# A change to a kernel

A Trainium2 kernel in raw Bass. Each change is traced through the code before it is run; then its result is given, and at the end why.

## The inputs

From the reference program:

~~~python
kernel_name = 'mk_conv_preact_d2_conv_nchw256_r2_e0f8a0'
~~~

The reference program's inputs, by name, type and shape:

~~~text
x: float32 [4, 128, 32, 32]
L0_conv_w_off: float32 [27, 128, 3, 3]
L0_conv_b_off: float32 [27]
L0_conv_weight: float32 [128, 128, 3, 3]
L0_conv_bias: float32 [128]
L0_conv_gamma: float32 [128]
L0_conv_beta: float32 [128]
L1_conv_w1: float32 [128, 128, 3, 3]
L1_conv_gamma1: float32 [128]
L1_conv_beta1: float32 [128]
L1_conv_w2: float32 [128, 128, 3, 3]
L1_conv_gamma2: float32 [128]
L1_conv_beta2: float32 [128]
~~~

## The kernel

This version passes the check below. Parts that the changes do not touch are left out, as marked.

~~~python
from contextlib import ExitStack
import concourse.bass as bass
from concourse import mybir
F32 = mybir.dt.float32
F32R = mybir.dt.float32r
I32 = mybir.dt.int32
ALU = mybir.AluOpType
ACT = mybir.ActivationFunctionType
AX = mybir.AxisListType
B, C, H, W = 4, 128, 32, 32
P = 128
K = 3
TAPS = K * K
HW = H * W
OFFC = 3 * TAPS
GRP = 32
EPS = 1e-5
BIG = 512
# ... lines 19 to 32 left out
WROWS = 8
WGRPS = H // WROWS
SPECULATED = 3
RING = 2
ROWS = H + 2
PW = W + 2
# ... lines 39 to 41 left out
def build(nc, x, w_off, b_off, wd, bias, gamma, beta, w1, g1, be1, w2, g2, be2, out):
# ... lines 43 to 47 left out
    with ExitStack() as ctx:
        def sb(name, shape, dt=F32, of=None):
            return (of or ctx).enter_context(nc.sbuf_tensor(name, shape, dt))
        def sem(name):
            return ctx.enter_context(nc.semaphore(name))
        GN0, GN8, GN1, BN1, BN2 = range(5)
        xs = sb("xs", [P, B, HW])
        xb = sb("xb", [P, B, HW])
        xhi = sb("xhi", [P, RING * ROWS, PW], F32R)
        xlo = sb("xlo", [P, RING * ROWS, PW], F32R)
# ... lines 58 to 60 left out
        q1 = sb("q1", [P, TAPS, P], F32R)
        with ExitStack() as own:
            wscr = sb("wscr", [P, C * TAPS], F32, own)
        q2 = sb("q2", [P, TAPS, P], F32R)
# ... lines 65 to 70 left out
        zpad = sb("zpad", [K * W, 2 * P])
        ident = sb("ident", [P, P])
        g32 = sb("g32", [P, P])
        g16 = sb("g16", [P, P])
# ... lines 75 to 80 stand in the diff
        coli = sb("coli", [P, K * WC], I32)
        rowi = sb("rowi", [P, WR], I32)
        ctab = sb("ctab", [P, K, WC])
        rtab = sb("rtab", [P, WR])
# ... lines 85 to 89 left out
        st = sb("st", [P, 5, 2 * B, 6])
        mv = sb("mv", [P, 5, B, 2])
        nsm = sb("nsm", [P, 5, 10, B])
# ... lines 93 to 120 left out
        r1 = sb("r1", [P, B, HW])
        PS = ctx.enter_context(nc.psum_tensor("PS", [P, 2 * B, BIG], F32))
# ... lines 123 to 127 left out
        Q_PS = PS[:, 2, P:P + K * P]
        FZ_PS = [PS[:, m, 0:P] for m in range(2)]
        FO_PS = [PS[:, 2 + m, 0:P] for m in range(2)]
        x_in = [sem(f"x_in{b}") for b in range(B)]
        woff_in, wd_in, w1_in, w2_in, vec_in, boff_in = (
            sem(n) for n in ("woff_in", "wd_in", "w1_in", "w2_in", "vec_in", "boff_in"))
        gps, consts, dch, pads, zeroed, tabs, tab_ok = (
            sem(n) for n in ("gps", "consts", "dch", "pads", "zeroed", "tabs", "tab_ok"))
        gn_in, gn_mean, gn_dev, gn_msq, gn_var, gn_std, gn_ok = (
            sem(n) for n in ("gn_in", "gn_mean", "gn_dev", "gn_msq", "gn_var", "gn_std", "gn_ok"))
        xhi_ok, xlo_ok, xn_ok = sem("xhi_ok"), sem("xlo_ok"), sem("xn_ok")
        xt_mm, xthi_ok, xtlo_ok, zpad_out = sem("xt_mm"), sem("xthi_ok"), sem("xtlo_ok"), sem("zpad_out")
        xt_out = [sem(f"xt_out{b}") for b in range(B)]
        patch_in = [sem(f"patch_in{i}") for i in range(PATCHES)]
        woff_t, woff_hi, woff_ok = sem("woff_t"), sem("woff_hi"), sem("woff_ok")
        wd_t, wd_hi, wd_ok = sem("wd_t"), sem("wd_hi"), sem("wd_ok")
        off_mm, off_tail, off_sum, off_t = (sem(n) for n in ("off_mm", "off_tail", "off_sum", "off_t"))
        rep_in = [sem(f"rep_in{b}") for b in range(B)]
        mask_ok, far_in, far_t, far_ok = (sem(n) for n in ("mask_ok", "far_in", "far_t", "far_ok"))
        hat_d, hat_a, hat_ok, rowm_ok, vt_ok = (sem(n) for n in ("hat_d", "hat_a", "hat_ok", "rowm_ok", "vt_ok"))
        s_mm, shi_ok, slo_ok = sem("s_mm"), sem("shi_ok"), sem("slo_ok")
        v_mm, vhi_ok, vlo_ok = sem("v_mm"), sem("vhi_ok"), sem("vlo_ok")
        o_mm, y_ok, y_done = sem("o_mm"), sem("y_ok"), sem("y_done")
        tern_fold, tern_ex, tern_in, tern_tr, tern_rd, tern_bc, tern_th, tern_c, tern_b, tern_ok = (
            sem(n) for n in ("tern_fold", "tern_ex", "tern_in", "tern_tr", "tern_rd", "tern_bc", "tern_th",
                             "tern_c", "tern_b", "tern_ok"))
        q_t, q_ok = sem("q_t"), sem("q_ok")
        f_om, f_pos, f_xn, f_xl, f_xw, f_zmm, f_z, f_v, f_s, f_mm, f_y, f_any = (
# ... lines 156 to 167 stand in the diff
        IN_LOOP = [(n, b) for b in range(B - 1) for n in (GN8, GN1) if (n, b) != (GN1, B - 2)]
        def images(n, b):
            return slice(b, B if n == GN0 and b else b + 1)
        def group_sums(n, b):
            at = images(n, b)
            if n == GN0:
                return PS[:, 6, at], PS[:, 6, B + at.start:B + at.stop]
            bank, col = (2, P) if (n, b) in IN_LOOP else (7, 0)
            col += 4 * (2 * b + (n == GN1))
            return PS[:, bank, col:col + 1], PS[:, bank, col + 2:col + 3]
        def scale_of(n, b):
            return nsm[:, n, 8, b:b + 1]
        def shift_of(n, b):
            return nsm[:, n, 9, b:b + 1]
        def inner(img, b):
            r = b % RING * ROWS + 1
            return img[:, r:r + H, 1:1 + W]
        def plain(b):
            return xb[:, b, :]
        def chunk(m, n):
            return m[:, n // 2, (n % 2) * BIG:(n % 2 + 1) * BIG]
        def ychunk(n):
            return plain(n // 2)[:, (n % 2) * BIG:(n % 2 + 1) * BIG]
        def chunk_rows(img, n):
            r = n // 2 % RING * ROWS + 1 + (n % 2) * (H // 2)
            return img[:, r:r + H // 2, 1:1 + W]
        def square(a):
            return a.rearrange("p (h w) -> p h w", w=W)
# ... lines 196 to 227 left out
        PARTS = ((0, 4), (4, TAPS))
# ... lines 229 to 242 left out
        def _(sp):
            for b in range(B):
                sp.dma_start(xs[:, b, :], x_v[:, b, :]).then_inc(x_in[b], 16)
# ... lines 246 to 280 left out
                store_pixels(b)
                replicate(b)
            for n in range(PATCHES, CHUNKS):
# ... lines 284 to 290 stand in the diff
        @block.gpsimd
        def _(pool):
            g = nc.gpsimd
# ... lines 294 to 308 left out
            for img in (xhi, xlo):
                m = img[:, :, :].bitcast(F32)
                by_image = m.rearrange("p (b r) w -> p b r w", b=RING)
# ... lines 312 to 322 left out
            for i, arrived in enumerate((w1_in, w2_in)):
                pool.wait_ge(arrived, 16)
                n = C * TAPS
                for level in range(FOLDS):
                    src = wraw[i] if level == 0 else fold[i]
                    n //= 2
                    g.tensor_tensor(fold[i][:, 0:n], src[:, 0:n], src[:, n:2 * n], ALU.add).then_inc(tern_fold, 1)
                    pool.wait_ge(tern_fold, FOLDS * i + level + 1)
            def distances(n):
# ... lines 332 to 337 left out
                g.tensor_tensor(hat_rows(n).rearrange("p (y x r) -> p y x r", y=K, x=K),
                                om_at(n, 0).unsqueeze(3).to_broadcast([P, K, K, WR]),
                                rtab[:, :].unsqueeze(1).unsqueeze(1).to_broadcast([P, K, K, WR]), ALU.subtract).then_inc(hat_d, 1)
                g.tensor_tensor(hat_cols(n).rearrange("p (y x j) -> p y x j", y=K, x=K),
                                om_at(n, TAPS).unsqueeze(3).to_broadcast([P, K, K, WC]),
                                ctab[:, :, :].unsqueeze(1).to_broadcast([P, K, K, WC]), ALU.subtract).then_inc(hat_d, 1)
            def outer(n):
# ... lines 345 to 350 left out
                g.tensor_tensor(rowm[:, n % 2, :, :].rearrange("p (y x) r -> p y x r", y=K),
                                hat_rows(n).rearrange("p (y x r) -> p y x r", y=K, x=K),
                                om_at(n, 2 * TAPS).unsqueeze(3).to_broadcast([P, K, K, WR]), ALU.mult).then_inc(rowm_ok, 1)
# ... lines 354 to 356 left out
                g.tensor_tensor(vt[:, n % 2, :, :].rearrange("p t (r j) -> p t r j", r=WR),
                                rowm[:, n % 2, :, :].unsqueeze(3).to_broadcast([P, TAPS, WR, WC]),
                                hat_cols(n).rearrange("p (t j) -> p t j", t=TAPS).unsqueeze(2)
                                .to_broadcast([P, TAPS, WR, WC]), ALU.mult).then_inc(vt_ok, 1)
            def add_y(b, h):
                pool.wait_ge(y_norm, b + 1)
                g.tensor_tensor(chunk(xs, 2 * b + h), chunk(xs, 2 * b + h), ychunk(2 * b + h), ALU.add).then_inc(x1_ok, 1)
            for n in range(-5, CHUNKS):
                if 0 <= n + 3 < CHUNKS:
                    outer(n + 3)
                if n + 5 < CHUNKS:
# ... lines 368 to 381 stand in the diff
            pe.wait_ge(consts, 3)
            pe.wait_ge(woff_in, 16)
            v = woff_raw[:, :].rearrange("o (c k) -> o k c", k=TAPS)
            for k in range(TAPS):
                last = t.transpose(PS[:, 0, k * OFFC:(k + 1) * OFFC], v[:, k, :], ident[0:OFFC, 0:OFFC])
            last.then_inc(woff_t, 1)
            def turn_deformable(m):
# ... lines 389 to 391 left out
                for k in range(K * m, K * m + K):
                    last = t.transpose(PS[:, 1 + m, (k % K) * P:(k % K + 1) * P], v[:, k, :], ident[:, :])
                last.then_inc(wd_t, 1)
            def group_mean(n, b):
                pe.wait_ge(gn_in, order(n, b) + 1)
                t.matmul(group_sums(n, b)[0], (g16 if n == GN8 else g32)[:, :], mv[:, n, images(n, b), 0],
                         start=True, stop=True).then_inc(gn_mean, 1)
            def group_square(n, b):
                pe.wait_ge(gn_dev, order(n, b) + 1)
                t.matmul(group_sums(n, b)[1], (g16 if n == GN8 else g32)[:, :], nsm[:, n, 1, images(n, b)],
                         start=True, stop=True).then_inc(gn_msq, 1)
            group_mean(GN0, 0)
            group_square(GN0, 0)
# ... lines 405 to 444 left out
            def sample(n, u):
# ... lines 446 to 454 left out
                hi, lo = (m[:, n % 2, :].rearrange("k (t q w) -> k q t w", t=TAPS, q=4) for m in (shi, slo))
# ... lines 456 to 462 left out
            def combine(b, k, piece):
# ... lines 464 to 469 left out
                for tap in PIECES[piece]:
                    ky, kx = K - 1 - tap // K, tap % K
                    s = (WROWS * k + ky) % 16
                    hi, lo = (m[:, s:s + WROWS, tap, :] for m in (vhi, vlo))
# ... lines 474 to 478 left out
            def far_turn():
                pe.wait_ge(far_in, 1)
                t.transpose(PS[0:1, 2, P:P + GRP], far[:, B:B + 1], ident[0:GRP, 0:GRP]).then_inc(far_t, 1)
# ... lines 482 to 496 left out
            def beside(n):
# ... lines 498 to 509 left out
                for b in range(B - 1):
                    for m, first in ((GN8, CH * (b + 1) + 3), (GN1, CH * (b + 2) + 1)):
# ... lines 512 to 514 left out
                        if (m, b) in IN_LOOP and n == first + 1:
                            group_square(m, b)
                            return gn_var, order(m, b) + 1
# ... lines 518 to 537 left out
            def conv_part(q, b, h, part, done):
                src, ready = ((xhi, xhi_ok), (xlo, xlo_ok))[part] if done is c1_mm else ((xhi, r1hi_ok), (xlo, r1lo_ok))[part]
                pe.wait_ge(ready, B + b + 1 if done is c1_mm else 2 * b + h + 1 + (h == 0))
                for k in range(TAPS):
                    r = b % RING * ROWS + h * (H // 2) + k // K
                    last = t.matmul(PS[:, 2 * b + h, :], q[:, k, :], src[:, r:r + H // 2, k % K:k % K + W],
# ... lines 544 to 549 stand in the diff
            near = pe.value_load(fari[0:1, 0:1], min_val=0, max_val=1)
            with pe.If(near == 1):
                for n in range(SPECULATED, CHUNKS):
                    slot(n)
                conv_part(q1, 0, 0, 0, c1_mm)
                for piece in range(1, len(PIECES)):
# ... lines 556 to 561 stand in the diff
                pe.wait_ge(vt_ok, SPECULATED + 4)
                n = SPECULATED - 1 + PATCHES
                pe.wait_ge(patch_in[n % PATCHES], patches_through(n))
                pe.sem_inc(v_mm, B * PAIRS - pairs_through(SPECULATED - 1))
# ... lines 566 to 586 left out
                for n, b in IN_LOOP:
                    group_mean(n, b)
                    group_square(n, b)
                pe.wait_ge(gn_var, order(*IN_LOOP[-1]) + 1)
                for step in range(2):
                    tern_sums(step)
                for i in range(2 * K):
                    turn_ternary(i)
# ... lines 595 to 615 stand in the diff
            act.dma_start(woff_raw[:, :], w_off.rearrange(flat)).then_inc(woff_in, 16)
            act.dma_start(wd_raw[:, :], wd.rearrange(flat)).then_inc(wd_in, 16)
# ... lines 618 to 630 stand in the diff
                    act.wait_ge(off_mm if n == GN0 else c1_mm, 2 * (b - RING) + 2)
                a.activation(inner(xhi, b), square(xs[:, b, :]), ACT.Identity, bias=shift_of(n, b),
                             scale=scale_of(n, b)).then_inc(xhi_ok, 1)
            def whole(n, b):
                a.activation(plain(b), xs[:, b, :], ACT.Identity, bias=shift_of(n, b),
                             scale=scale_of(n, b)).then_inc(xn_ok, 1)
            def normalise_y(b):
                act.wait_ge(gn_ok, order(GN8, b) + 1)
                a.activation(plain(b), plain(b), ACT.Identity, bias=shift_of(GN8, b),
                             scale=scale_of(GN8, b)).then_inc(y_norm, 1)
# ... lines 641 to 654 left out
            def hats(n):
# ... lines 656 to 659 left out
                a.activation(v, v, ACT.Relu, scale=-1.0, bias=1.0).then_inc(hat_ok, 1)
            def weights_hi(n, part):
# ... lines 662 to 664 left out
                lo, hi = (P * tap for tap in PARTS[part])
                a.activation(shi[:, n % 2, lo:hi], S_PS[:, lo:hi], ACT.Copy).then_inc(shi_ok, 1)
# ... lines 667 to 673 left out
            def output(b, k):
# ... lines 675 to 677 left out
                a.activation(plain(b)[:, k * WROWS * W:(k + 1) * WROWS * W], O_PS, ACT.Identity, bias=v_bias).then_inc(y_ok, 1)
            def centre_weights(i):
                act.wait_ge(tern_th, 1)
                a.activation(wraw[i][:, :], wraw[i][:, :], ACT.Identity, bias=tw[:, 36 + i:37 + i]).then_inc(tern_c, 1)
            def copy_weights(i):
                act.wait_ge(q_t, i + 1)
                a.activation((q1, q2)[i // K][:, i % K * K:i % K * K + K, :],
                             Q_PS.rearrange("p (k o) -> p k o", k=K), ACT.Copy).then_inc(q_ok, 1)
            def beside(n):
                for b in range(B - 1):
                    if n == CH * (b + 1) + 5:
                        root(GN8, b)
                    if n == CH * (b + 1) + 6:
                        normalise_y(b)
                    if b < B - 2 and n == CH * (b + 2) + 3:
                        root(GN1, b)
                    if b < B - 2 and n == CH * (b + 2) + 4:
                        heads(GN1, b)
                    if b < B - 2 and n == CH * (b + 2) + 5:
                        whole(GN1, b)
                if n in (TERN + 7, TERN + 8):
                    centre_weights(n - TERN - 7)
            def slot(n):
# ... lines 701 to 707 left out
                    copy_weights(TURNS.index(n))
                if n >= 0:
                    sampled_hi(n, 1)
                if n + 2 < CHUNKS:
# ... lines 712 to 717 stand in the diff
            for m in range(K):
                act.wait_ge(wd_t, m + 1)
                a.activation(wdhi[:, K * m:K * m + K, :], PS[:, 1 + m, 0:K * P].rearrange("p (k o) -> p k o", k=K),
                             ACT.Copy).then_inc(wd_hi, 1)
            root(GN0, 1)
            heads(GN0, 1)
            whole(GN0, 1)
            for b in range(2, B):
                for h in range(2):
                    tail(2 * b - 4 + h)
                heads(GN0, b)
                whole(GN0, b)
# ... lines 730 to 742 left out
            a.activation(warm[:, :], warm[:, :], ACT.Sqrt)
# ... lines 744 to 747 left out
            with act.If(near == 1):
                for n in range(SPECULATED, CHUNKS):
                    slot(n)
# ... lines 751 to 756 stand in the diff
                act.wait_ge(o_mm, PIECES_SPECULATED + 1)
                act.sem_inc(hat_ok, CHUNKS - SPECULATED - 4)
                act.wait_ge(shi_ok, 2 * SPECULATED + 4)
# ... lines 760 to 765 left out
                for b in range(B):
                    act.wait_ge(f_xw, b * TAPS * NT * 2) if b else None
                    a.activation(inner(xhi, 0), square(xs[:, b, :]), ACT.Identity, bias=shift_of(GN0, b),
                                 scale=scale_of(GN0, b)).then_inc(f_xn, 1)
                    a.activation(xnt[:, :], xs[:, b, :], ACT.Identity, bias=shift_of(GN0, b),
                                 scale=scale_of(GN0, b)).then_inc(f_xn, 1)
# ... lines 772 to 778 left out
                act.sem_inc(y_done, 1)
                for n, b in IN_LOOP:
                    root(n, b)
                    if n == GN8:
                        normalise_y(b)
                    else:
                        heads(n, b)
                        whole(n, b)
                for i in range(2):
# ... lines 788 to 816 stand in the diff
            steps = [0]
            def link(ins):
                steps[0] += 1
                ins.then_inc(dch, 1)
                dve.wait_ge(dch, steps[0])
# ... lines 822 to 827 stand in the diff
                if a_.shape[-1] == 1:
                    return d.scalar_tensor_tensor(out=out, in0=a_, scalar=a_, in1=c_, op0=ALU.mult, op1=ALU.add)
                link(d.tensor_tensor(scratch, a_, a_, ALU.mult))
                return d.tensor_tensor(out, scratch, c_, ALU.add)
            def deviation(n, b):
                s = small(n, b)
                dve.wait_ge(gn_mean, order(n, b) + 1)
                d.tensor_scalar(s[4], group_sums(n, b)[0], -1.0, None, ALU.mult)
                link(d.tensor_tensor(s[0], mv[:, n, images(n, b), 0], group_sums(n, b)[0], ALU.subtract))
                square_plus(s[1], s[0], mv[:, n, images(n, b), 1], s[3]).then_inc(gn_dev, 1)
# ... lines 838 to 860 stand in the diff
                src = xs[:, b, :] if n != GN8 else plain(b)
                return d.bn_stats(st[:, n, 2 * b + h, :], src[:, h * BIG:(h + 1) * BIG])
            def image_stats(n, b, last=True, halves=(0, 1)):
                for h in halves:
                    ins = half_stats(n, b, h)
                link(ins)
                ins = d.bn_aggr(mv[:, n, b, :], st[:, n, 2 * b:2 * b + 2, :])
                if last:
                    ins.then_inc(gn_in, 1)
            def stats_x1(b):
                dve.wait_ge(x1_ok, 2 * b + 2)
                image_stats(GN1, b)
            def tails(n, b):
                dve.wait_ge(xn_ok, (B if n == GN1 else 0) + b + 1)
                d.tensor_tensor(inner(xlo, b), square(plain(b)), inner(xhi, b), ALU.subtract).then_inc(xlo_ok, 1)
# ... lines 876 to 881 left out
            def weights_sums():
                dve.wait_ge(tern_fold, 2 * FOLDS)
                for i in range(2):
                    d.tensor_reduce(tw[:, 3 * i:3 * i + 1], fold[i][:, 0:C * TAPS >> FOLDS], AX.X, ALU.add)
                dve.wait_ge(tern_ex, 4)
                v = tw[:, 0:6].rearrange("p (i c) -> p i c", c=3)[:, :, 2]
                d.tensor_scalar(v, v, -1.0, None, ALU.mult).then_inc(tern_in, 1)
            def weights_reduce():
# ... lines 890 to 893 left out
                d.tensor_scalar(tw[0:6, 14:20], ident[0:6, 0:6], tw[0:6, 7:8], None, ALU.mult).then_inc(tern_rd, 1)
            def weights_thresholds():
# ... lines 896 to 906 left out
                d.tensor_tensor(upper, top, third, ALU.subtract).then_inc(tern_th, 1)
# ... lines 908 to 913 left out
            def ternary(i):
                dve.wait_ge(tern_b, i + 1)
                d.scalar_tensor_tensor(out=wraw[i][:, :], in0=wraw[i][:, :], scalar=tw[:, 32 + i:33 + i], in1=wscr[:, :],
                                       op0=ALU.is_gt, op1=ALU.subtract).then_inc(tern_ok, 1)
# ... lines 918 to 928 left out
            def largest(b):
                dve.wait_ge(off_t, 2 * b + 2)
                ins = d.tensor_reduce(far[:, b:b + 1], omr[0:GRP, b, 2:2 + H, 0:2 * TAPS], AX.XY, ALU.max,
# ... lines 932 to 939 left out
            def weights_lo(n, part):
                dve.wait_ge(shi_ok, 2 * n + part + 1)
                lo, hi = (P * tap for tap in PARTS[part])
                d.tensor_tensor(slo[:, n % 2, lo:hi], S_PS[:, lo:hi], shi[:, n % 2, lo:hi], ALU.subtract).then_inc(slo_ok, 1)
            def sampled_lo(n, u):
# ... lines 945 to 947 left out
                for src, places in v_parts(n, u):
                    last = d.tensor_tensor(places(vlo), src, places(vhi), ALU.subtract)
                last.then_inc(vlo_ok, 1)
            def beside(n):
# ... lines 952 to 955 left out
                for b in range(B - 1):
# ... lines 957 to 959 left out
                    if n == CH * (b + 1) + 5:
                        scale_shift(GN8, b, v_gamma, v_beta)
                    if b < B - 2:
                        if n == CH * (b + 2):
                            stats_x1(b)
                        if n == CH * (b + 2) + 3:
                            scale_shift(GN1, b)
                        if n == CH * (b + 2) + 6:
                            tails(GN1, b)
                if TERN <= n < TERN + 11 and n not in (TERN + 5, TERN + 6):
                    tern_step(n - TERN)
            def sums_read(n):
# ... lines 972 to 975 left out
                for b in range(B - 1):
                    for m, first in ((GN8, CH * (b + 1) + 3), (GN1, CH * (b + 2) + 1)):
                        if (m, b) in IN_LOOP and n == first:
                            deviation(m, b)
                        if (m, b) in IN_LOOP and n == first + 1:
                            variance(m, b)
            def slot(n):
                if n >= 0:
                    sampled_lo(n, 0)
                    sums_read(n)
                    sampled_lo(n, 1)
                if n + 2 < CHUNKS:
# ... lines 988 to 993 stand in the diff
            variance(GN0, 0)
            scale_shift(GN0, 0)
            dve.wait_ge(woff_hi, 1)
            d.tensor_tensor(woffT[:, :, GRP:GRP + OFFC], PS[:, 0, 0:TAPS * OFFC].rearrange("p (k o) -> p k o", k=TAPS),
                            woffT[:, :, 0:OFFC], ALU.subtract).then_inc(woff_ok, 1)
            dve.wait_ge(x_in[1], 16)
            image_stats(GN0, 1, last=False)
            tails(GN0, 0)
            for b in (2, 3):
                dve.wait_ge(x_in[b], 16)
                image_stats(GN0, b, last=b == B - 1)
# ... lines 1005 to 1007 left out
            link(d.tensor_scalar(ci[:, 3:4], ci[:, 0:1], 5, 1, ALU.logical_shift_right, ALU.bitwise_and))
            deviation(GN0, 1)
            d.tensor_copy(ctab[:, :, :].rearrange("p k j -> p (k j)"), coli[:, :])
            d.tensor_copy(rtab[:, :], rowi[:, :])
            link(d.tensor_copy(cf[:, 1:4], ci[:, 1:4]))
            variance(GN0, 1)
            link(d.scalar_tensor_tensor(out=cf[:, 0:1], in0=cf[:, 2:3], scalar=float(COL0[1]), in1=cf[:, 1:2],
                                        op0=ALU.mult, op1=ALU.subtract))
            scale_shift(GN0, 1)
            d.tensor_scalar(ctab[:, :, :], ctab[:, :, :], cf[:, 0:1], None, ALU.add).then_inc(tab_ok, 1)
            d.tensor_scalar(rtab[:, :], rtab[:, :], cf[:, 3:4], None, ALU.subtract).then_inc(tab_ok, 1)
            for m in range(K):
                dve.wait_ge(wd_hi, m + 1)
                d.tensor_tensor(wdlo[:, K * m:K * m + K, :], PS[:, 1 + m, 0:K * P].rearrange("p (k o) -> p k o", k=K),
                                wdhi[:, K * m:K * m + K, :], ALU.subtract).then_inc(wd_ok, 1)
            tails(GN0, 1)
            def pixels_lo(b):
                dve.wait_ge(xthi_ok, b + 1)
                d.tensor_tensor(xtt[:, b % 2, :, 1, :], T_PS[b % 2], xtt[:, b % 2, :, 0, :], ALU.subtract).then_inc(xtlo_ok, 1)
            def offsets(n):
# ... lines 1028 to 1030 left out
                d.scalar_tensor_tensor(out=omh[:, n % 2, :], in0=OFF_PS[n % 4][0:GRP, :], scalar=boffc[:, 0:1],
                                       in1=omt[:, n % 2, :], op0=ALU.add, op1=ALU.add).then_inc(off_sum, 1)
# ... lines 1033 to 1038 left out
            for n in range(2 * B):
                offsets(n)
                if n in (1, 3):
                    tails(GN0, 2 + n // 2)
# ... lines 1043 to 1050 left out
                slot(n)
            dve.wait_ge(far_ok, 1)
            before = steps[0]
            near = dve.value_load(fari[0:1, 0:1], min_val=0, max_val=1)
# ... lines 1055 to 1060 stand in the diff
                dve.wait_ge(f_om, 4)
                d.tensor_scalar(ci[:, 1:2], ci[:, 0:1], 5, None, ALU.logical_shift_right).then_inc(f_pos, 1)
                dve.wait_ge(f_pos, 1)
                d.tensor_copy(cf[:, 2:3], ci[:, 1:2])
# ... lines 1065 to 1068 left out
                d.tensor_scalar(bxf[:, :], bxf[:, :], cf[:, 1:2], None, ALU.add)
                d.tensor_scalar(rowj[:, :], colf[:, 0:NT], float(TR), cf[:, 2:3], ALU.mult, ALU.add).then_inc(f_pos, 1)
                dve.wait_ge(f_pos, 3)
                for b in range(B):
# ... lines 1073 to 1076 left out
                    d.tensor_tensor(y_, o[:, :, 0:TAPS, :], base, ALU.add)
                    d.tensor_tensor(x_, o[:, :, TAPS:2 * TAPS, :],
                                    bxf[:, :].unsqueeze(1).unsqueeze(3).to_broadcast([P, NT, TAPS, TR]), ALU.add)
# ... lines 1080 to 1082 left out
                for b in range(B):
                    d.memset(plain(b), 0.0).then_inc(f_pos, 1)
                dve.wait_ge(f_pos, 3 + 2 * B)
                for b in range(B):
                    d.tensor_scalar(plain(b), plain(b), v_bias, None, ALU.add).then_inc(f_pos, 1)
# ... lines 1088 to 1091 left out
                for b in range(B):
                    dve.wait_ge(f_xn, 2 * b + 2)
                    d.tensor_tensor(inner(xlo, 0), square(xnt[:, :]), inner(xhi, 0), ALU.subtract).then_inc(f_xl, 1)
                    dve.wait_ge(f_xl, b + 1)
                    with dve.Fori(0, TAPS) as k:
                        it = b * TAPS + k
                        done = [0]
                        def step(ins):
                            done[0] += 1
                            ins.then_inc(f_any, 1)
                            dve.wait_ge(f_any, it * 7 + 1 + done[0])
                        for j in range(NT):
# ... lines 1104 to 1107 left out
                            for part, src in enumerate((xhi, xlo)):
                                d.tensor_copy(xwin[:, part, j % 2, :, :],
                                              src[:, 1 + j * TR:1 + (j + 1) * TR, 1:1 + W]).then_inc(f_xw, 1)
# ... lines 1111 to 1120 left out
                        step(d.tensor_tensor(v, v, mask[at].unsqueeze(3).to_broadcast([P, NT, TR, NT]), ALU.mult))
                        for pt in range(NT):
                            for half in range(2):
# ... lines 1124 to 1126 left out
                                d.tensor_tensor(vany[:, half, :, :].rearrange("p j (a w) -> p j a w", w=W),
                                                r_.unsqueeze(3).to_broadcast([P, 4, TR, W]),
                                                c_.unsqueeze(1).to_broadcast([P, 4, TR, W]), ALU.mult).then_inc(f_v, 1)
# ... lines 1130 to 1134 left out
                            y = plain(b)[:, pt * P:(pt + 1) * P]
                            d.tensor_tensor(y, y, FO_PS[pt % 2], ALU.add).then_inc(f_y, 1)
                dve.wait_ge(y_done, 1)
                half_stats(GN8, B - 1, 0)
                for b in range(B - 1):
                    image_stats(GN8, b)
                    deviation(GN8, b)
                    variance(GN8, b)
                    scale_shift(GN8, b, v_gamma, v_beta)
                    if b < B - 2:
                        stats_x1(b)
                        deviation(GN1, b)
                        variance(GN1, b)
                        scale_shift(GN1, b)
# ... lines 1149 to 1205 stand in the diff
    import numpy as np
    import concourse.bacc as bacc
    from concourse.bass_utils import run_bass_kernel_spmd
    nc = bacc.Bacc("TRN2", target_bir_lowering=False, num_devices=1)
# ... lines 1210 to 1217 left out
~~~

## The check

Each version is built for the chip and then run in the instruction-level simulator with its race detector on. The run must end, and the outputs must be finite and agree with the reference within bounds. A version can fail by a data race, a semaphore race, a deadlock, NaN or inf, wrong values, a read of memory that it has not written, or a refusal by the build. The simulator fills memory that was never written with NaN and refuses most reads of bytes that still belong to an earlier tile. The race detector takes semaphore waits and drains, with what follows from them, as order. Queue order serves between TensorE's matmuls and transposes, except in the row-tile case below; on another engine it does not order a compute instruction's write after an earlier compute instruction's read, whatever the distance. It also counts as data races, when nothing orders them, two engines on one PSUM bank and 32-partition quadrant, reads included; two matmuls from different row tiles of one tiling mode into one bank and quadrant; and two Pool instructions in which different Q7 cores both read or both write the same 16 partitions, the cores being counted from each operand's start partition. A wait on an engine's compute instruction covers its earlier compute instructions. Most reads of SBUF or PSUM bytes last written under another tensor's name are refused, padding included.

## Change 1, to the kernel above

~~~diff
--- before.py
+++ after.py
@@ -75,6 +75,7 @@
         ones = sb("ones", [P, P])
         boffc = sb("boffc", [GRP, 1])
         warm = sb("warm", [GRP, 1])
+        eps = sb("eps", [P, 1])
         vec = sb("vec", [P, 8])
         ci = sb("ci", [P, 4], I32)
         cf = sb("cf", [P, 4])
@@ -156,12 +157,10 @@
             sem(n) for n in ("f_om", "f_pos", "f_xn", "f_xl", "f_xw", "f_zmm", "f_z", "f_v", "f_s", "f_mm", "f_y", "f_any"))
         y_norm, x1_ok = sem("y_norm"), sem("x1_ok")
         c1_mm, c2_mm = sem("c1_mm"), sem("c2_mm")
-        r1_ok, r1hi_ok, r1lo_ok = sem("r1_ok"), sem("r1hi_ok"), sem("r1lo_ok")
-        rx_ok, f_scaled, f_act, f_sum, f_relu, out_done = (
-            sem(n) for n in ("rx_ok", "f_scaled", "f_act", "f_sum", "f_relu", "out_done"))
+        r1_first, r1_ok, r1hi_ok, r1lo_ok = (sem(n) for n in ("r1_first", "r1_ok", "r1hi_ok", "r1lo_ok"))
+        f_scaled, f_relu, out_done = (sem(n) for n in ("f_scaled", "f_relu", "out_done"))
         out_ok = [sem(f"out_ok{n}") for n in range(2 * B)]
-        DVE_CHUNKS, POOL_CHUNKS = range(0, 2 * B, 2), range(1, 2 * B, 2)
-        OUT_ORDER = (0, 2, 1, 4, 3, 6, 5, 7)
+        POOL_CHUNKS = 3
         v_bias, v_gamma, v_beta, v_g1, v_be1, v_g2, v_be2 = (vec[:, i:i + 1] for i in range(7))
         def order(n, b):
             return {GN0: min(b, 1), GN8: 2 + 2 * b, GN1: 3 + 2 * b, BN1: 2 + 2 * B, BN2: 3 + 2 * B}[n]
@@ -284,7 +283,7 @@
                 fetch_patches(n)
             for n in range(CHUNKS - PATCHES, CHUNKS):
                 sp.wait_ge(patch_in[n % PATCHES], patches_through(n))
-            for n in OUT_ORDER:
+            for n in range(2 * B):
                 sp.wait_ge(out_ok[n], 1)
                 sp.dma_start(out_v[:, n // 2, (n % 2) * BIG:(n % 2 + 1) * BIG], ychunk(n)).then_inc(out_done, 16)
             sp.wait_ge(out_done, 16 * 2 * B)
@@ -368,14 +367,9 @@
                     distances(n + 5)
                 if n >= CH and n % CH in (7, 8):
                     add_y(n // CH - 1, n % CH - 7)
-            for n in DVE_CHUNKS:
-                pool.wait_ge(r1_ok, n + 1)
-                g.tensor_tensor(ychunk(n), chunk(r1, n), chunk(xs, n), ALU.add).then_inc(rx_ok, 1)
-            for m, n in enumerate(POOL_CHUNKS):
-                pool.wait_ge(f_act, m + 1)
-                g.tensor_tensor(ychunk(n), ychunk(n), chunk(r1, n), ALU.add).then_inc(f_sum, 1)
-            pool.wait_ge(f_relu, B)
-            g.tensor_tensor(ychunk(n), ychunk(n), chunk(xs, n), ALU.add).then_inc(out_ok[n], 1)
+            for n in range(POOL_CHUNKS):
+                pool.wait_ge(f_relu, n + 1)
+                g.tensor_tensor(ychunk(n), ychunk(n), chunk(xs, n), ALU.add).then_inc(out_ok[n], 1)
         @block.tensor
         def _(pe):
             t = nc.tensor
@@ -544,6 +538,22 @@
                                     start=(k == 0 and part == 0), stop=(k == TAPS - 1 and part == 1))
                 if part:
                     last.then_inc(done, 1)
+            def convolutions():
+                between = {(0, 0): [(group_mean, GN1, B - 2)],
+                           (0, 1): [(group_square, GN1, B - 2), (group_mean, GN8, B - 1)],
+                           (0, 2): [(group_square, GN8, B - 1)],
+                           (1, 2): [(group_mean, GN1, B - 1)], (1, 3): [(group_square, GN1, B - 1)]}
+                for b in range(B):
+                    for m in range(4):
+                        if (b, m) not in ((0, 0), (0, 1)):
+                            conv_part(q1, b, m // 2, m % 2, c1_mm)
+                        if b == 0 and m == 0:
+                            continue
+                        for sums, n, i in between.get((b, m - 1 if b == 0 else m), ()):
+                            sums(n, i)
+                for b in range(B):
+                    for m in range(4):
+                        conv_part(q2, b, m // 2, m % 2, c2_mm)
             for n in range(-2, SPECULATED):
                 slot(n)
             pe.wait_ge(far_ok, 1)
@@ -556,6 +566,7 @@
                     combine(B - 1, WGRPS - 1, piece)
                 conv_part(q1, 0, 0, 1, c1_mm)
                 pe.wait_ge(y_ok, WGRPS * B)
+                convolutions()
             with pe.Else():
                 t.matmul(O_PS, wdhi[:, 0, :], vhi[:, 0:WROWS, TAPS - 1, :], start=False, stop=True).then_inc(o_mm, 1)
                 pe.wait_ge(shi_ok, 2 * SPECULATED + 4)
@@ -595,21 +606,7 @@
                 pe.wait_ge(q_ok, 2 * K)
                 for part in range(2):
                     conv_part(q1, 0, 0, part, c1_mm)
-            between = {(0, 0): [(group_mean, GN1, B - 2)],
-                       (0, 1): [(group_square, GN1, B - 2), (group_mean, GN8, B - 1)],
-                       (0, 2): [(group_square, GN8, B - 1)],
-                       (1, 2): [(group_mean, GN1, B - 1)], (1, 3): [(group_square, GN1, B - 1)]}
-            for b in range(B):
-                for m in range(4):
-                    if (b, m) not in ((0, 0), (0, 1)):
-                        conv_part(q1, b, m // 2, m % 2, c1_mm)
-                    if b == 0 and m == 0:
-                        continue
-                    for sums, n, i in between.get((b, m - 1 if b == 0 else m), ()):
-                        sums(n, i)
-            for b in range(B):
-                for m in range(4):
-                    conv_part(q2, b, m // 2, m % 2, c2_mm)
+                convolutions()
         @block.scalar
         def _(act):
             a = nc.scalar
@@ -618,13 +615,22 @@
             act.wait_ge(zeroed, 2)
             act.dma_start(boffc[0:OFFC, :], b_off.rearrange("(c a) -> c a", a=1)).then_inc(boff_in, 16)
             a.activation(warm[:, :], warm[:, :], ACT.Sqrt)
-            act.wait_ge(zeroed, 3)
+            act.wait_ge(zeroed, 4)
             act.wait_ge(woff_t, 1)
             a.activation(woffT[:, :, 0:OFFC], PS[:, 0, 0:TAPS * OFFC].rearrange("p (k o) -> p k o", k=TAPS),
                          ACT.Copy).then_inc(woff_hi, 1)
             def root(n, b):
-                act.wait_ge(gn_var, order(n, b) + 1)
-                a.activation(nsm[:, n, 3, images(n, b)], nsm[:, n, 2, images(n, b)], ACT.Sqrt).then_inc(gn_std, 1)
+                if n in (GN8, GN1):
+                    act.wait_ge(gn_var, order(n, b) + 1)
+                    a.activation(nsm[:, n, 3, images(n, b)], nsm[:, n, 2, images(n, b)], ACT.Sqrt).then_inc(gn_std, 1)
+                    return
+                if n in (BN1, BN2):
+                    act.wait_ge(gn_in, order(n, b) + 1)
+                    var = mv[:, n, 0:1, 1]
+                else:
+                    act.wait_ge(gn_msq, order(n, b) + 1)
+                    var = group_sums(n, b)[1]
+                a.activation(nsm[:, n, 3, images(n, b)], var, ACT.Sqrt, bias=eps[:, 0:1]).then_inc(gn_std, 1)
             def heads(n, b):
                 act.wait_ge(gn_ok, order(n, b) + 1)
                 if b >= RING:
@@ -712,6 +718,29 @@
                     weights_hi(n + 2, 0)
                     weights_hi(n + 2, 1)
                 beside(n)
+            def finish():
+                root(GN1, B - 2)
+                root(GN8, B - 1)
+                normalise_y(B - 1)
+                heads(GN1, B - 2)
+                whole(GN1, B - 2)
+                root(GN1, B - 1)
+                heads(GN1, B - 1)
+                whole(GN1, B - 1)
+                root(BN1, 0)
+                act.wait_ge(gn_ok, order(BN1, 0) + 1)
+                for n, hi in [(1, 1), (0, 1), (1, 0)] + [(n, hi) for n in range(2, 2 * B) for hi in (1, 0)]:
+                    if (n, hi) == (0, 1):
+                        act.wait_ge(r1_first, 1)
+                    if hi and n // 2 >= RING:
+                        act.wait_ge(c2_mm, 2 * (n // 2 - RING) + 2)
+                    dst, src, done = ((chunk(r1, n), PS[:, n, :], r1_ok), (chunk_rows(xhi, n), square(PS[:, n, :]), r1hi_ok))[hi]
+                    a.activation(dst, src, ACT.Relu, bias=shift_of(BN1, 0), scale=scale_of(BN1, 0)).then_inc(done, 1)
+                root(BN2, 0)
+                act.wait_ge(gn_ok, order(BN2, 0) + 1)
+                for n in range(2 * B):
+                    act.wait_ge(f_scaled, n + 1)
+                    a.activation(ychunk(n), ychunk(n), ACT.Relu, bias=shift_of(BN2, 0)).then_inc(f_relu, 1)
             root(GN0, 0)
             heads(GN0, 0)
             whole(GN0, 0)
@@ -751,6 +780,7 @@
                 output(B - 1, WGRPS - 1)
                 act.wait_ge(y_ok, WGRPS * B)
                 act.sem_inc(y_done, 1)
+                finish()
             with act.Else():
                 act.wait_ge(vt_ok, SPECULATED + 4)
                 act.wait_ge(hat_d, 2 * SPECULATED + 10)
@@ -788,29 +818,7 @@
                     centre_weights(i)
                 for i in range(2 * K):
                     copy_weights(i)
-            root(GN1, B - 2)
-            root(GN8, B - 1)
-            normalise_y(B - 1)
-            heads(GN1, B - 2)
-            whole(GN1, B - 2)
-            root(GN1, B - 1)
-            heads(GN1, B - 1)
-            whole(GN1, B - 1)
-            root(BN1, 0)
-            act.wait_ge(gn_ok, order(BN1, 0) + 1)
-            for n in range(2 * B):
-                if n // 2 >= RING:
-                    act.wait_ge(c2_mm, 2 * (n // 2 - RING) + 2)
-                for dst, src, done in ((chunk_rows(xhi, n), square(PS[:, n, :]), r1hi_ok), (chunk(r1, n), PS[:, n, :], r1_ok)):
-                    a.activation(dst, src, ACT.Relu, bias=shift_of(BN1, 0), scale=scale_of(BN1, 0)).then_inc(done, 1)
-            root(BN2, 0)
-            act.wait_ge(gn_ok, order(BN2, 0) + 1)
-            for n in POOL_CHUNKS:
-                a.activation(ychunk(n), PS[:, n, :], ACT.Identity, bias=shift_of(BN2, 0),
-                             scale=scale_of(BN2, 0)).then_inc(f_act, 1)
-            for m, n in enumerate(POOL_CHUNKS):
-                act.wait_ge(f_sum, m + 1)
-                a.activation(ychunk(n), ychunk(n), ACT.Relu).then_inc(f_relu, 1)
+                finish()
         @block.vector
         def _(dve):
             d = nc.vector
@@ -822,6 +830,7 @@
             d.memset(warm[:, :], 0.0).then_inc(zeroed, 1)
             d.memset(boffc[:, :], 0.0).then_inc(zeroed, 1)
             d.memset(woffT[:, :, :].bitcast(F32), 0.0).then_inc(zeroed, 1)
+            d.memset(eps[:, :], EPS).then_inc(zeroed, 1)
             def small(n, b):
                 return [nsm[:, n, i, images(n, b)] for i in range(10)]
             def square_plus(out, a_, c_, scratch):
@@ -838,23 +847,33 @@
             def variance(n, b):
                 s = small(n, b)
                 if n in (BN1, BN2):
-                    var = mv[:, n, 0:1, 1]
+                    dve.wait_ge(gn_in, order(n, b) + 1)
                     d.tensor_scalar(s[4], mv[:, n, 0:1, 0], -1.0, None, ALU.mult)
-                else:
+                    d.tensor_scalar(s[7], mv[:, n, 0:1, 1], EPS, -0.5, ALU.add, ALU.mult).then_inc(gn_var, 1)
+                elif n != GN0:
                     dve.wait_ge(gn_msq, order(n, b) + 1)
-                    var = group_sums(n, b)[1]
-                d.tensor_scalar(s[2], var, EPS, None, ALU.add).then_inc(gn_var, 1)
+                    d.tensor_scalar(s[2], group_sums(n, b)[1], EPS, None, ALU.add)
+                    d.tensor_scalar(s[7], group_sums(n, b)[1], EPS, -0.5, ALU.add, ALU.mult).then_inc(gn_var, 1)
             def scale_shift(n, b, weight=None, shift=None):
                 s = small(n, b)
                 dve.wait_ge(gn_std, order(n, b) + 1)
+                if n == GN0:
+                    d.tensor_scalar(s[7], group_sums(n, b)[1], EPS, -0.5, ALU.add, ALU.mult).then_inc(gn_var, 1)
                 link(d.reciprocal(s[5], s[3]))
-                link(d.scalar_tensor_tensor(out=s[6], in0=s[5], scalar=-0.5, in1=s[5], op0=ALU.mult, op1=ALU.mult))
-                link(d.tensor_tensor(s[6], s[6], s[2], ALU.mult))
-                link(d.scalar_tensor_tensor(out=s[8], in0=s[6], scalar=1.5, in1=s[5], op0=ALU.add, op1=ALU.mult))
+                inverse = s[5]
+                if n == GN0 and b:
+                    link(d.tensor_tensor(s[6], s[5], s[5], ALU.mult))
+                    link(d.tensor_tensor(s[1], s[6], s[7], ALU.mult))
+                elif weight is None:
+                    link(d.scalar_tensor_tensor(out=s[1], in0=s[5], scalar=s[5], in1=s[7], op0=ALU.mult, op1=ALU.mult))
+                else:
+                    inverse = s[6]
+                    d.scalar_tensor_tensor(out=s[1], in0=s[5], scalar=s[5], in1=s[7], op0=ALU.mult, op1=ALU.mult)
+                    link(d.tensor_scalar(s[6], s[5], weight, None, ALU.mult))
+                link(d.scalar_tensor_tensor(out=s[8], in0=s[1], scalar=1.5, in1=inverse, op0=ALU.add, op1=ALU.mult))
                 if weight is None:
                     d.tensor_tensor(s[9], s[4], s[8], ALU.mult).then_inc(gn_ok, 1)
                 else:
-                    link(d.tensor_scalar(s[8], s[8], weight, None, ALU.mult))
                     d.scalar_tensor_tensor(out=s[9], in0=s[4], scalar=s[8], in1=shift, op0=ALU.mult,
                                            op1=ALU.add).then_inc(gn_ok, 1)
             def half_stats(n, b, h):
@@ -988,6 +1007,51 @@
                     weights_lo(n + 2, 0)
                     weights_lo(n + 2, 1)
                 beside(n)
+            def finish():
+                stats_x1(B - 2)
+                deviation(GN1, B - 2)
+                variance(GN1, B - 2)
+                dve.wait_ge(y_done, 1)
+                image_stats(GN8, B - 1, halves=(1,))
+                scale_shift(GN1, B - 2)
+                deviation(GN8, B - 1)
+                variance(GN8, B - 1)
+                scale_shift(GN8, B - 1, v_gamma, v_beta)
+                dve.wait_ge(y_norm, B)
+                d.tensor_tensor(xs[:, B - 1, :], xs[:, B - 1, :], plain(B - 1), ALU.add).then_inc(x1_ok, 2)
+                stats_x1(B - 1)
+                tails(GN1, B - 2)
+                deviation(GN1, B - 1)
+                variance(GN1, B - 1)
+                scale_shift(GN1, B - 1)
+                tails(GN1, B - 1)
+                def conv_stats(n, done):
+                    for m in range(2 * B):
+                        dve.wait_ge(done, m + 1)
+                        ins = d.bn_stats(st[:, n, m, :], PS[:, m, :])
+                    link(ins)
+                    d.bn_aggr(mv[:, n, 0, :], st[:, n, :, :]).then_inc(gn_in, 1)
+                conv_stats(BN1, c1_mm)
+                variance(BN1, 0)
+                scale_shift(BN1, 0, v_g1, v_be1)
+                dve.wait_ge(gn_ok, order(BN1, 0) + 1)
+                d.tensor_scalar(chunk(r1, 0), PS[:, 0, :], scale_of(BN1, 0), shift_of(BN1, 0), ALU.mult, ALU.add).then_inc(r1_first, 1)
+                dve.wait_ge(r1_first, 1)
+                d.tensor_scalar(chunk(r1, 0), chunk(r1, 0), 0.0, None, ALU.max).then_inc(r1_first, 1)
+                for n in range(2 * B):
+                    dve.wait_ge(r1_ok, n) if n else dve.wait_ge(r1_first, 2)
+                    dve.wait_ge(r1hi_ok, n + 1 + (n == 0))
+                    d.tensor_tensor(chunk_rows(xlo, n), square(chunk(r1, n)), chunk_rows(xhi, n), ALU.subtract).then_inc(r1lo_ok, 1)
+                conv_stats(BN2, c2_mm)
+                variance(BN2, 0)
+                scale_shift(BN2, 0, v_g2, v_be2)
+                dve.wait_ge(gn_ok, order(BN2, 0) + 1)
+                for n in range(2 * B):
+                    d.scalar_tensor_tensor(out=ychunk(n), in0=PS[:, n, :], scalar=scale_of(BN2, 0), in1=chunk(r1, n),
+                                           op0=ALU.mult, op1=ALU.add).then_inc(f_scaled, 1)
+                for n in range(POOL_CHUNKS, 2 * B):
+                    dve.wait_ge(f_relu, n + 1)
+                    d.tensor_tensor(ychunk(n), ychunk(n), chunk(xs, n), ALU.add).then_inc(out_ok[n], 1)
             dve.wait_ge(x_in[0], 16)
             image_stats(GN0, 0)
             deviation(GN0, 0)
@@ -1055,6 +1119,7 @@
             with dve.If(near == 1):
                 for n in range(SPECULATED, CHUNKS):
                     slot(n)
+                finish()
                 near_steps = steps[0]
             with dve.Else():
                 steps[0] = before
@@ -1149,57 +1214,8 @@
                         tails(GN1, b)
                 for step in range(11):
                     tern_step(step)
+                finish()
                 assert steps[0] == near_steps
-            stats_x1(B - 2)
-            deviation(GN1, B - 2)
-            variance(GN1, B - 2)
-            dve.wait_ge(y_done, 1)
-            image_stats(GN8, B - 1, halves=(1,))
-            scale_shift(GN1, B - 2)
-            deviation(GN8, B - 1)
-            variance(GN8, B - 1)
-            scale_shift(GN8, B - 1, v_gamma, v_beta)
-            dve.wait_ge(y_norm, B)
-            d.tensor_tensor(xs[:, B - 1, :], xs[:, B - 1, :], plain(B - 1), ALU.add).then_inc(x1_ok, 2)
-            stats_x1(B - 1)
-            tails(GN1, B - 2)
-            deviation(GN1, B - 1)
-            variance(GN1, B - 1)
-            scale_shift(GN1, B - 1)
-            tails(GN1, B - 1)
-            def conv_stats(n, done):
-                for m in range(2 * B):
-                    dve.wait_ge(done, m + 1)
-                    ins = d.bn_stats(st[:, n, m, :], PS[:, m, :])
-                link(ins)
-                link(d.bn_aggr(mv[:, n, 0, :], st[:, n, :, :]))
-            conv_stats(BN1, c1_mm)
-            variance(BN1, 0)
-            scale_shift(BN1, 0, v_g1, v_be1)
-            for n in range(2 * B):
-                dve.wait_ge(r1_ok, n + 1)
-                d.tensor_tensor(chunk_rows(xlo, n), square(chunk(r1, n)), chunk_rows(xhi, n), ALU.subtract).then_inc(r1lo_ok, 1)
-            conv_stats(BN2, c2_mm)
-            variance(BN2, 0)
-            scale_shift(BN2, 0, v_g2, v_be2)
-            dve.wait_ge(gn_ok, order(BN2, 0) + 1)
-            def scaled(m):
-                n = DVE_CHUNKS[m]
-                dve.wait_ge(rx_ok, m + 1)
-                d.scalar_tensor_tensor(out=ychunk(n), in0=PS[:, n, :], scalar=scale_of(BN2, 0),
-                                       in1=ychunk(n), op0=ALU.mult, op1=ALU.add).then_inc(f_scaled, 1)
-            scaled(0)
-            for m in range(B):
-                if m < B - 1:
-                    scaled(m + 1)
-                n = DVE_CHUNKS[m]
-                dve.wait_ge(f_scaled, m + 1)
-                d.scalar_tensor_tensor(out=ychunk(n), in0=ychunk(n), scalar=shift_of(BN2, 0),
-                                       in1=chunk(xs, n), op0=ALU.add, op1=ALU.max).then_inc(out_ok[n], 1)
-                if m:
-                    n = POOL_CHUNKS[m - 1]
-                    dve.wait_ge(f_relu, m)
-                    d.tensor_tensor(ychunk(n), ychunk(n), chunk(xs, n), ALU.add).then_inc(out_ok[n], 1)
 _INS = ["x", "L0_conv_w_off", "L0_conv_b_off", "L0_conv_weight", "L0_conv_bias", "L0_conv_gamma", "L0_conv_beta",
         "L1_conv_w1", "L1_conv_gamma1", "L1_conv_beta1", "L1_conv_w2", "L1_conv_gamma2", "L1_conv_beta2"]
 def kernel(**inputs):
~~~

### Trace

1. Hunks in order.
 - New `eps` [P,1].
 - Semaphores: `r1_first` added; `rx_ok`, `f_act`, `f_sum` dropped; `POOL_CHUNKS = 3`.
 - SP stores in order 0..7.
 - Pool's tail is now three adds into `xb`.
 - PE's convolution tail becomes `convolutions()`, called in both branches.
 - ACT waits `zeroed` 4. `root` reads the variance directly for GN0 and BN, with bias `eps`. `finish()` reorders the r1 evacuation of banks 0 to 7 and the last relu.
 - DVE: `eps` memset; new `variance` and `scale_shift` (slots s[1], s[6], s[7]); `finish()` with chunk 0 of r1 and a new final combine; the shared tail moves into both branches.

2. Is `eps` written before it is read? `d.memset(eps[:, :], EPS).then_inc(zeroed, 1)` is the fourth `zeroed` increment, and ACT has `act.wait_ge(zeroed, 4)` before its first `root`. All four come from one engine. The wait also covers the `woffT` memset. Closed.

3. GN0 statistics in bank 6. `variance(GN0, ·)` now emits nothing. For b=0, PE's `gn_msq` reaches 1 and ACT reads `group_sums(n, b)[1]`. DVE's next bank 6 access is in `scale_shift`, after `dve.wait_ge(gn_std, 1)`, so the two readers never overlap. PE's next bank 6 write, `group_mean(GN0, 1)`, waits for `gn_in` 2. That comes from `image_stats(GN0, 3)`, later on DVE than the s[7] read, and DVE had already waited for ACT. For b=1 the slice is 1:4. `deviation` finishes its bank reads before `gn_dev`, then come `gn_msq` 2, ACT, `gn_std` 2 and DVE.

4. Later PE writes of bank 6 lie in omitted lines. The `gn_var` increment still exists for GN0 and now follows both the ACT read and the DVE read, so a guard on `gn_var` 2 or `gn_ok` 2 covers both. One question remains: `gn_var` 2 now needs ACT's `root(GN0, 1)`, which stands behind the three `wd_t` waits. A PE wait on `gn_var` 2 ahead of `turn_deformable` would be a cycle. PE's order there is left out, and nothing printed shows such a wait.

5. Arithmetic of `scale_shift`. s7 = -0.5(v+eps) and s5 = 1/std. s1 = s5·s5·s7, and s8 = (s1+1.5)·s5, the same Newton step as before. With a weight, s6 = s5·weight and s8 = (s1+1.5)·s6, which is equal. The three-image form uses tensor operands only: s6 = s5², s1 = s6·s7. Is the unlinked s1 stale at its use? `link(d.tensor_scalar(s[6], s[5], weight...))` follows it, and waiting on that instruction covers s1. s7 is covered by the reciprocal's link. s[1] was read by PE in `group_square`; `gn_msq`, then `gn_std`, order that read before the overwrite. s[3] as scratch is read before `gn_dev`, hence before ACT writes it.

6. GN8 and GN1 variance now reads its bank twice, with `gn_var` on the second read, so guards on `gn_var` cover both. In the tail, `gn_in` 8 belongs to (GN1,2), 9 to (GN8,3) and 10 to (GN1,3). PE's `group_mean(GN8, 3)` into bank 7 waits for 9, issued after `variance(GN1, 2)`; the next waits for 10, after `variance(GN8, 3)`. Conv1's own write of bank 7 needs `xhi_ok` for image 3, hence `gn_ok` of (GN1,3). Closed.

7. BN counters. GN0 gives 2 `gn_in` increments and the eight others bring it to 10. `conv_stats(BN1)` makes 11 = order 10 + 1, and BN2 makes 12. DVE waits for it in `variance`; ACT waits for the same value in `root`. Both only read `mv`. `gn_std` then holds DVE until ACT is done, and s4 and s7 are covered by the reciprocal's link. ACT sees `gn_ok` 11 and later 12.

8. r1 evacuation. ACT order is (1,1), (0,1), (1,0), (2,1), (2,0), (3,1), ... DVE reads bank 0 while ACT may read bank 1; these are different banks. ACT enters bank 0 after `act.wait_ge(r1_first, 1)`, so DVE's read has finished. The second `r1_first` increment follows DVE's own wait for the first, and the in-place max is ordered by it.

9. Do the counts name the right chunks? `r1hi_ok`: 1 after chunk 1, 2 after chunk 0, then n+1. DVE waits `n + 1 + (n == 0)`: 2, 2, 3, ..., 8. `r1_ok`: 1 after chunk 1, then n after chunk n. DVE waits n for n≥1 and `r1_first` 2 for chunk 0. At n=7 the values are 7 and 8, both produced.

10. Can PE overwrite a bank still to be read? Bank 0 with q2 waits for `r1hi_ok` 2, which follows ACT's only read of it and, through `r1_first`, DVE's. Bank 1 is doubtful: (1,0) reads it after `r1hi_ok` is already 2, and part 0 for h=1 waits only for 2. But PE's preceding `conv_part(q2, 0, 0, 1)` waits for `r1lo_ok` 2. That needs DVE's chunk 1, hence `r1_ok` 1, hence (1,0) done. Bank 2 waits for `r1hi_ok` 4, issued after (2,0). Bank 3 follows `r1lo_ok` 4, hence `r1_ok` 3. Bank 7 follows `r1lo_ok` 8, hence `r1_ok` 7. All closed.

11. Ring reuse and deadlock. ACT at (4,1) waits for `c2_mm` 2, which needs `r1hi_ok` 2 and `r1lo_ok` 2, all from chunks 0 and 1 already issued. (6,1) waits for `c2_mm` 4, needing only 4 and 4. DVE writes `xlo` for chunk 4 after `r1hi_ok` 5, behind that ACT wait, and `c2_mm` is raised on part 1, so PE's lo reads have finished. No cycle.

12. Final combine. DVE forms scale·PS + r1 into `ychunk(n)`. Chunks 1 to 7 of r1 were awaited through `r1_ok` 7. Bank n was awaited through `c2_mm`. ACT waits `f_scaled` n+1, applies relu with the shift, and raises `f_relu`. Pool takes 0,1,2 and DVE 3..7, each at `f_relu` n+1. The result is relu(scale·PS + shift + r1) + xs; the old max(s + xs, xs) form equals it. Pool's operands are all SBUF. DVE awaited the last `x1_ok` of every image before `f_scaled`, so `xs` reaches Pool ordered. `tails` reads of `xb` precede several DVE self-waits before the overwrite. Each `out_ok[n]` gets one increment, matching SP.

13. Branch duplication. PE calls `convolutions()` after chunk (0,0)'s two parts on both paths, so `c1_mm` still totals 8. ACT and DVE call `finish()` once per path. DVE resets `steps[0] = before`; both paths contain five in-loop `scale_shift` calls (GN8 three times, GN1 twice) plus the same `finish()`, so the changed link count moves both alike and `assert steps[0] == near_steps` should hold. Every helper named is defined before use.

14. Weighing. No printed line yields a fault. The riskiest new access is ACT's late read of bank 1 at (1,0), closed by PE's `r1lo_ok` wait of 2 before it reaches bank 1. The remaining doubt is the unseen PE order around `gn_var` 2 and the bank 6 reuse. The forecast is that the version passes.

Verdict before the run: it passes the check (chance of passing: 84 in 100).

### Result

The version passed the check. It also gave the right result on a Trainium2 chip.

## Why change 1 passed

A near version failed with a semaphore race:

~~~text
SemaphoreRace: DVE (I-6068) waits for semaphore $200 r1_ok >= 1, which can be met by DVE (I-6066) (incremented it to 1) and also by Activation (I-4987) (incremented it to 2), Activation (I-4989) (incremented it to 3), Activation (I-4991) (incremented it to 4): on hardware the wait may pass after either.
~~~

From that version to this one:

~~~diff
--- before.py
+++ after.py
@@ -1038,7 +1038,7 @@
                 d.tensor_scalar(chunk(r1, 0), PS[:, 0, :], scale_of(BN1, 0), shift_of(BN1, 0), ALU.mult, ALU.add).then_inc(r1_first, 1)
                 dve.wait_ge(r1_first, 1)
-                d.tensor_scalar(chunk(r1, 0), chunk(r1, 0), 0.0, None, ALU.max).then_inc(r1_ok, 1)
+                d.tensor_scalar(chunk(r1, 0), chunk(r1, 0), 0.0, None, ALU.max).then_inc(r1_first, 1)
                 for n in range(2 * B):
-                    dve.wait_ge(r1_ok, n + 1)
+                    dve.wait_ge(r1_ok, n) if n else dve.wait_ge(r1_first, 2)
                     dve.wait_ge(r1hi_ok, n + 1 + (n == 0))
                     d.tensor_tensor(chunk_rows(xlo, n), square(chunk(r1, n)), chunk_rows(xhi, n), ALU.subtract).then_inc(r1lo_ok, 1)
~~~

The easiest place to break is chunk 0 of `r1`, which DVE now writes while ACT writes chunks 1 to 7. In the near version both engines raised `r1_ok`: DVE's `ALU.max` and ACT's seven evacuations. DVE's first wait was then `r1_ok >= 1`. The message says this can be met by DVE (I-6066) or by ACT (I-4987, I-4989, I-4991). ACT's (1, 0) evacuation does not wait for the max, so the value 1 did not show that the in-place max of chunk 0 had finished. The rule comes from the message: a wait must not be one that another engine's increment can also meet when that increment is ordered neither after the wait nor after the increments the wait counts.

The passing version sends the max to `r1_first` and waits `dve.wait_ge(r1_ok, n) if n else dve.wait_ge(r1_first, 2)`. Both increments of `r1_first` are DVE's, the second issued behind `dve.wait_ge(r1_first, 1)`. `r1_ok` is ACT's alone. ACT's `dst` order gives `r1_ok` 1 after chunk 1 and 7 after chunk 7, so waiting for n names chunk n.

Bank 0 has two readers. `act.wait_ge(r1_first, 1)` ahead of (0, 1) keeps ACT off it until DVE has read it. `c2` writes bank 0 only after `r1hi_ok` 2.

The trace in hindsight. The forecast was right. Steps 8 and 9 decided it: they place the second `r1_first` increment behind DVE's wait for the first and map `r1_ok` 1 to 7 and `r1hi_ok` 1 to 8 onto chunks. They never asked which engines raise `r1_ok`, which is the near version's fault, so that risk was closed by counts only. Recounting `gn_in` 8 to 12, `c1_mm` 8, `r1lo_ok` 2, 4 and 8, and the five in-loop `scale_shift` calls agrees. Steps 3 and 4 rested on left-out PE lines for the reuse of bank 6 and for any wait on `gn_var` 2. The pass settles, for the simulator, that no cycle or race arises there, and the chip run gave right results. Step 13's assert doubt is settled as well.

To carry over. When one chunk of a counted series moves to another engine, check that no wait can be met by another engine's increment that is ordered neither after the wait nor after the increments it counts; giving the moved chunk its own semaphore ensures this. Then recount every wait on the series against the new issue order.
